# A change to a kernel

A Trainium2 kernel in raw Bass. Each change is traced through the code before it is run; then its result is given, and at the end why.

## The inputs

From the reference program:

~~~python
kernel_name = 'mk_gnn_ffn_d1_gnn_r8_d2da37'
~~~

The reference program's inputs, by name, type and shape:

~~~text
x: float32 [6250, 256]
src: int32 [200000]
dst: int32 [200000]
L0_gnn_W1: float32 [256, 256]
L0_gnn_b1: float32 [256]
L0_gnn_W2: float32 [256, 256]
L0_gnn_b2: float32 [256]
L0_gnn_W3: float32 [256, 256]
L0_gnn_b3: float32 [256]
L0_ffn_attention_mask: float32 [8, 1, 1, 512]
L0_ffn_wr: float32 [256, 1]
L0_ffn_br: float32 [1]
L0_ffn_w1: float32 [256, 1024]
L0_ffn_b1: float32 [1024]
L0_ffn_w2: float32 [1024, 256]
L0_ffn_b2: float32 [256]
~~~

## The kernel

This version passes the check below. Parts that the changes do not touch are left out, as marked.

~~~python
from contextlib import ExitStack
import math
import numpy as np
import concourse.bass as bass
from concourse import mybir
ALU = mybir.AluOpType
ACT = mybir.ActivationFunctionType
AX = mybir.AxisListType
F32 = mybir.dt.float32
F16 = mybir.dt.float16
I32 = mybir.dt.int32
RED = bass.bass_isa.ReduceOp
P = 128
D = 256
HALVES = D // P
N = 6250
TILES = -(-N // P)
NP = TILES * P
LAST = N - (TILES - 1) * P
E = 200000
EJ = 13
ET = P * EJ
# ... lines 23 to 29 stand in the diff
DWIN = TD * P // W
# ... lines 31 to 36 stand in the diff
    reach = [math.sqrt(min(d, N) / N) for d in (BASE[w], BASE[w] + WIDTH[w])]
    n = E * (reach[1] - reach[0])
    return math.ceil((n + MARGIN * math.sqrt(n)) / P)
QUOTA = [quota(w) for w in range(WN)]
DSTEPS = sum(QUOTA[:SPARSE0])
CHD = -(-DSTEPS // P)
SSTEPS = sum(QUOTA[SPARSE0:])
CHS = -(-SSTEPS // P)
# ... lines 45 to 48 left out
SFIRST = [sum(QUOTA[SPARSE0:SPARSE0 + i]) for i in range(TS + 1)]
# ... lines 50 to 58 left out
RUNS = runs_of(0, DWIN) + runs_of(SPARSE0, WN)
# ... lines 60 to 67 left out
BWIN = 16
EVACS = DWIN // W
PER_TILE = P // BWIN
ASLOTS = 3
# ... lines 72 to 77 stand in the diff
PAIRS = TILES // PAIR_TILES
BLK = 448
HID = 4 * D
HM = HID // P
# ... lines 82 to 108 stand in the diff
SPARSE_STEP = {q: sum(QUOTA[SPARSE0 + Q[p] - TD] for p in SPARSE_Q if p < q) for q in SPARSE_Q}
TILE_PAIR = [FIRST[P // W * n] // 2 for n in range(TD)] + [NPAIR]
# ... lines 111 to 121 left out
    return due
DUE = due_units()
# ... lines 124 to 130 stand in the diff
    for i, u in enumerate(table):
        out.setdefault(u, []).append(i)
# ... lines 133 to 142 stand in the diff
EXTRA_INS = by_unit(EXTRA_IN_AT)
FETCHES = by_unit(FETCH_AT)
# ... lines 145 to 147 left out
TABLES = 14 + 2 * len(RUNS)
def build(nc, x, dst_rows, edges, gw, gb, wr, br, w1, b1, w2, b2, out):
    ctx = ExitStack()
    with ctx:
# ... lines 152 to 161 left out
        small, smalli = sb("small", [P, 24]), sb("smalli", [P, 8], I32)
# ... lines 163 to 167 left out
def graph(nc, ctx, space, ones, route, small, smalli, b1_sb, br_b, x, dst_rows, edges, gw, gb, wr, br, b1, b2, turned_xn):
    def sb(name, shape, dt=F32):
        return ctx.enter_context(nc.sbuf_tensor(name, shape, dt))
    def sem(name):
        return ctx.enter_context(nc.semaphore(name))
    def dram(name, shape, dt=F32):
        return nc.dram_tensor(name, shape, dt, kind="Internal").ap()
    area_a, area_b, area_r, area_t, area_g, area_w = (space[n][:] for n in ("a", "b", "ring", "tables", "rows", "work"))
    adj = dram("adj", (TD, P, TILES * P), F16)
    lo_dram = dram("lo_dram", (WCOLS, P))
    tab_dram = dram("tab_dram", (WN, 3))
    deg_dram = dram("deg_dram", (NP, 1))
# ... lines 180 to 187 stand in the diff
    at = 5 * SBASE // 2
    high16 = area_a[:, at:at + SSTEPS * 8].bitcast(F16).rearrange("p (s n) -> p s n", n=16)
# ... lines 190 to 197 left out
    found_rows = area_g[:, 0:WCOLS * P].rearrange("p (k e) -> p k e", k=WCOLS)
    lo_row = area_g[:, WCOLS * P:WCOLS * P + WN + 1]
# ... lines 200 to 208 stand in the diff
    at = SBASE + SBASE // 2
    ohi = area_t[:, at:at + RING * WC].bitcast(F16).rearrange("p (r i n) -> p r i n", r=RING, i=2)
    olo = area_t[:, at + RING * WC:at + RING * (WC + P)].bitcast(F16).rearrange("p (r n i) -> p r n i", r=RING, i=2)
    at = TILES * P // 2
    xn = area_t[:, at:at + KC * D].rearrange("p (i d) -> p i d", i=KC)
# ... lines 214 to 220 stand in the diff
    ep = area_w[:, 0:2 * D].rearrange("p (i d) -> p i d", i=2)
    u_sb = area_w[:, 2 * D:4 * D].rearrange("p (i d) -> p i d", i=2)
    xt = area_w[:, 2 * D:4 * D].rearrange("p (i d) -> p i d", i=2)
    fresh = area_w[:, 4 * D:6 * D].rearrange("p (i f n) -> p i f n", i=2, f=HALVES)
    x_again = area_w[:, 4 * D:6 * D].rearrange("p (i d) -> p i d", i=2)
    nodes = area_b.rearrange("p (t d) -> p t d", t=TILES)
    hh = [a.bitcast(F16).rearrange("p (t d) -> p t d", t=TILES) for a in (area_a, area_b, area_a)]
    hots_area = sb("hots", [P, HOTS, P], F16)
    hots_f = hots_area[:].rearrange("p s n -> p (s n)").bitcast(F32)
    turned, zeros = hots_f[:, 0:D], hots_f[:, 2 * D:3 * D]
    junk = [hots_f[:, i:i + P].bitcast(F16) for i in (D, D + P, 5 * D, 5 * D + P)]
    absw = hots_f[:, 3 * D:5 * D].rearrange("p (k n) -> p k n", k=HALVES)
    key_s, src_s = sb("key_s", [P, CHS * P]), sb("src_s", [P, CHS * P], I32)
    gw_sb, gb_sb = sb("gw_sb", [P, 3, HALVES, D]), sb("gb_sb", [P, 3, HALVES])
    ident, ident16, ones16 = sb("ident", [P, P]), sb("ident16", [P, P], F16), sb("ones16", [P, P], F16)
    zeros16 = sb("zeros16", [P, P], F16)
    iota16, iota_two, iota_four = sb("iota16", [P, WC], F16), sb("iota_two", [P, P, 2], F16), sb("iota_four", [P, P], F16)
# ... lines 238 to 244 left out
    first_j, per_tile = sb("first_j", [P, EJ]), sb("per_tile", [P, EJ])
    before, running = sb("before", [1, P]), sb("running", [P, P])
# ... lines 247 to 252 left out
    part_f = sb("part_f", [P, 1])
    degw, degs, by_tile = sb("degw", [P, (WCOLS - 1) * W]), sb("degs", [16, TS * 8]), sb("by_tile", [TILES, P])
# ... lines 255 to 261 stand in the diff
        "p_carry", "p_tiles", "p_steps", "p_order", "p_colsum", "low_out", "table_out"))
    row_in = [sem(f"row_in{k}") for k in range(WCOLS)]
    pair_in = [sem(f"pair_in{c}") for c in range(CH)]
    x_in = [sem(f"x_in{g}") for g in range(GROUPS)]
# ... lines 266 to 272 stand in the diff
        "more_step", "more_in", "more_hot", "more_sum", "more_out", "over", "passed"))
    (agg_d, spot, g_used, part_sum, summed, turned_s, relued, product_s, hi_s, lo_s) = (sem(n) for n in (
        "dense_sum", "spot", "gathered_used", "part_sum", "summed", "tile_turned", "relued", "product", "high", "low"))
    a_stored = [sem(f"a_stored{i}") for i in range(ASLOTS)]
    a_in = [sem(f"a_in{i}") for i in range(ASLOTS + 1)]
    g_in = [sem(f"g_in{i}") for i in range(GR)]
    e_in = [sem(f"e_in{i}") for i in range(2)]
    e_scaled = sem("extra_scaled")
    rows_out = [sem(f"rows_out{l}") for l in range(3)]
    xa_in = [sem(f"xa_in{i}") for i in range(2)]
    (m_v, m_p, stat_s, root_s, norm_s, xt_t, xt_o) = (sem(n) for n in (
        "m_max", "m_all", "stat_step", "root", "xn_ready", "xn_turned", "xt_out"))
    x_added, xt_st = sem("x_added"), [sem(f"xt_stored{i}") for i in range(2)]
# ... lines 286 to 293 stand in the diff
    colsum = pw[1][:, 0, 0:D]
# ... lines 295 to 309 stand in the diff
            def done(ins, name=None):
                steps["all"] += 1
                if name:
                    steps[name] = steps["all"]
                ins.then_inc(c_dve, 1)
                dve.wait_ge(c_dve, steps["all"])
# ... lines 316 to 321 left out
            done(dve.memset(zeros16[:], 0.0))
# ... lines 323 to 329 stand in the diff
            dve.wait_ge(c_init, 2)
            done(dve.tensor_copy(ident16[:], ident[:]))
            done(dve.memset(before[:, 0:1], -1.0))
            dve.wait_ge(p_carry, 1)
            done(dve.tensor_tensor_scan(before[:, 1:P], by_rows[0:1, 0:P - 1], ident[0:1, 1:P], -1.0, ALU.max, ALU.max), "before")
            dve.wait_ge(p_carry, 2)
# ... lines 336 to 342 stand in the diff
            group_scale(1)
            falls = larger[:].rearrange("p j w -> p (j w)").bitcast(F32)[:, 0:ET - 1]
# ... lines 345 to 347 left out
            done(dve.tensor_tensor(order, order, carry, ALU.max), "order")
# ... lines 349 to 408 left out
            def turned_picks():
                for i, (c, k) in enumerate(DSPANS):
                    done(dve.tensor_scalar(span_base[:, i:i + 1], step_base[:, c:c + 1], float(-W * P * k), None, ALU.add))
                    done(dve.tensor_scalar(turned_pick[:, i, :], iota_four[:], span_base[:, i:i + 1], None, ALU.is_equal),
# ... lines 413 to 419 stand in the diff
                done(dve.tensor_tensor(excess_row[0:1], excess_row[0:1], quota_row[0:1], ALU.subtract))
# ... lines 421 to 429 left out
                done(dve.tensor_scalar(rounds_f[:, 1:2], rounds_f[:, 1:2], 1.0, None, ALU.add))
                done(dve.tensor_scalar(rounds_f[:, 0:1], rounds_f[:, 0:1], 1.0, None, ALU.max))
# ... lines 432 to 438 stand in the diff
                done(dve.tensor_reduce(small[:, 2:3], colsum, AX.X, ALU.max), "bound squared")
                done(dve.scalar_tensor_tensor(absw, gw_sb[:, 1], -1.0, gw_sb[:, 1], ALU.mult, ALU.max), "magnitudes 1")
# ... lines 441 to 458 left out
            def sum_tile(q):
# ... lines 460 to 472 left out
                dve.scalar_tensor_tensor(tile, bank(q)[:, 0:D], f, ep[:, q % 2], ALU.mult, ALU.add).then_inc(part_sum, 1)
                dve.wait_ge(part_sum, q + 1)
                dve.scalar_tensor_tensor(tile, bank(q)[:, D:2 * D], f, tile, ALU.mult, ALU.add).then_inc(summed, 1)
            def low_tile(q):
                l, t = q // TILES + 1, Q[q]
# ... lines 478 to 493 stand in the diff
                dve.tensor_reduce(small[:, 18:19], peaks, AX.X, ALU.max).then_inc(m_v, 1)
                dve.wait_ge(m_p, 1)
# ... lines 496 to 545 left out
            def upto(limit):
                for u in range(at["u"] + 1, limit + 1):
                    for q in SUMS.get(u, ()):
                        sum_tile(q)
                        if q >= 2 * TILES:
                            add_x(q)
                            if q % KC == KC - 1:
                                norm_group((q - 2 * TILES) // KC)
                    for q in LOWS.get(u, ()):
# ... lines 555 to 562 stand in the diff
            done(dve.tensor_tensor(absw, gw_sb[:, 0], gw_sb[:, 0], ALU.mult), "squares")
# ... lines 564 to 607 left out
            while j < NPAIR:
                one_hots(j)
# ... lines 610 to 616 stand in the diff
                n = len(BATCHES[b])
# ... lines 618 to 620 left out
                for i in range(n):
                    pe.transpose(ag[0][:, i * P:i * P + P], key_f[:, i], ident[:])
                    mm = pe.transpose(ag[1][:, i * P:i * P + P], slo_f[:, i], ident[:])
                mm.then_inc(batch_t, 1)
            def turn_first(g):
# ... lines 626 to 628 left out
                for f in range(HALVES):
                    mm = pe.transpose(px[:, f * P:(f + 1) * P], nodes[:, g, f * P:(f + 1) * P], ident[:])
                mm.then_inc(l_t, 1)
            def product_first(g):
                pe.wait_ge(l_o, g + 1)
# ... lines 634 to 640 stand in the diff
            def first_products(until):
# ... lines 642 to 645 left out
            def step(s):
# ... lines 647 to 653 left out
                pe.matmul(pw[v % 2][:, h, half * WC:half * WC + WC], olo[:, j % RING, :, i], ohi[:, j % RING, i],
                          start=s == FIRST[w], stop=s == FIRST[w + 1] - 1, skip_group_check=True).then_inc(used, 1)
            def pair(j):
                for s in range(2 * j, min(2 * j + 2, DSTEPS)):
                    step(s)
# ... lines 659 to 687 stand in the diff
                    if i == 0:
                        pe.matmul(bank(q), ident16[:], hh[l][:, t, :], start=True, stop=False)
                    else:
                        g = SPARSE_STEP[q] + i - 1
                        pe.wait_ge(g_in[g % GR], 16 * (g // GR + 1))
                        pe.wait_ge(spot, g + 1)
# ... lines 694 to 700 stand in the diff
            def product(q):
                l = q // TILES + 1
                pe.wait_ge(relued, q + 1)
                pe.wait_ge(lo_s, q)
                for f in range(HALVES):
                    mm = pe.matmul(ph[:, 0:D], fresh[:, q % 2, f, :], gw_sb[:, l, f, :], start=f == 0, stop=f == HALVES - 1)
                mm.then_inc(product_s, 1)
            def turn_x(i):
                if i % KC == 0:
                    pe.wait_ge(norm_s, i // KC + 1)
# ... lines 711 to 717 stand in the diff
                with pe.Fori(0, again):
                    with pe.Fori(0, inner):
                        pe.reg_add(n, n, 1)
# ... lines 721 to 730 stand in the diff
                while at["u"] < limit:
# ... lines 732 to 755 left out
            for j in range(EJ):
                pe.wait_ge(c_dve, steps[f"larger {j}"])
                for k in range(WCOLS):
                    m = P if k < WCOLS - 1 else TS
                    mm = pe.matmul(counted[0:m, k:k + 1], larger[:, j, k * P:k * P + m], ones16[:, 0:1], start=False,
# ... lines 761 to 768 left out
            for c in range(CH):
                for n_done, (i, (e, k)) in enumerate((i, s) for i, s in enumerate(SPANS) if s[0] == c):
                    pe.matmul(of_steps[:, c, :], pick[:, i], low_thr[:, k, :], start=n_done == 0, stop=False,
                              skip_group_check=True)
                mm = pe.matmul(of_steps[:, c, :], offset_f[:, c * P:c * P + P], ident[0:1, 0:2], start=False, stop=True,
# ... lines 774 to 831 left out
        def _(act):
# ... lines 833 to 853 left out
            def put_first(t):
                act.wait_ge(l_t, t + 1)
                if t:
                    act.wait_ge(l_mm, t)
# ... lines 858 to 869 stand in the diff
                    act.wait_ge(agg_d, n - ASLOTS + 1)
                    act.wait_ge(a_stored[n % ASLOTS], 16 * (n // ASLOTS))
                act.wait_ge(used, FIRST[v * W + W])
# ... lines 873 to 887 left out
            def high(q):
                l, t = q // TILES + 1, Q[q]
                act.wait_ge(product_s, q + 1)
                act.activation(hh[l][:, t, 0:D], ph[:, 0:D], ACT.Copy, scale=factor[:, l, t:t + 1]).then_inc(hi_s, 1)
# ... lines 892 to 894 left out
            def xt_out(i):
# ... lines 896 to 902 stand in the diff
                    with act.Fori(0, inner):
                        act.reg_add(n, n, 1)
# ... lines 905 to 913 stand in the diff
                    for q in TURNS.get(u, ()):
                        relu(q)
                    for q in LOWS.get(u, ()):
                        if q == TILES:
                            act.wait_ge(c_dve, steps["factors 2"])
                        high(q)
                    if u in SPILL_AT:
                        spill(SPILL_AT.index(u))
                    for q in EXTRAS.get(u, ()):
                        extra_scaled(q)
                    for i in X_TURNS.get(u, ()):
                        xt_out(i)
                    for q in SUMS.get(u, ()):
                        if q >= 2 * TILES and q % KC == KC - 1:
                            root_x((q - 2 * TILES) // KC)
                at["u"] = max(at["u"], limit)
# ... lines 930 to 941 left out
            put_first(TILES - 1)
# ... lines 943 to 949 stand in the diff
            act.wait_ge(c_dve, steps["rounds"])
# ... lines 951 to 954 left out
            act.activation(dinv, ag[0][:, 0:TILES], ACT.Sqrt, bias=one_sb[:]).then_inc(rooted, 1)
# ... lines 956 to 967 stand in the diff
            pool.wait_ge(c_init, 1)
# ... lines 969 to 971 left out
            pool.iota(thr_f[:, 0:SPARSE0], pattern=[[W, SPARSE0]], base=0, channel_multiplier=0, **small_ok).then_inc(c_pool, 1)
# ... lines 973 to 983 left out
            for a, b in RUNS:
                q, s = QUOTA[a], slice(STEP_AT[a], STEP_AT[a] + QUOTA[a] * (b - a))
                pool.iota(base_i[:, s].rearrange("p (w i) -> p w i", i=q), pattern=[[WIDTH[a], b - a], [0, q]], base=BASE[a],
                          channel_multiplier=0).then_inc(c_pool, 1)
                pool.iota(offset_f[:, s].rearrange("p (w i) -> p w i", i=q), pattern=[[0, b - a], [P, q]], base=0,
                          channel_multiplier=0, **small_ok).then_inc(c_pool, 1)
            for a, b in ((DSTEPS, SBASE), (SBASE + SSTEPS, STEPS)):
                pool.iota(base_i[:, a:b], pattern=[[0, b - a]], base=-1, channel_multiplier=0).then_inc(c_pool, 1)
# ... lines 992 to 998 stand in the diff
                pool.indirect_dma_start(found_rows[0:m, k, :], None, dst_rows.rearrange("p (j e) -> (p j) e", e=P),
                                        bass.IndirectOffsetOnAxis(tile_i[0:m, k:k + 1], 0)).then_inc(row_in[k], 16)
            pool.wait_ge(c_dve, steps["edge of each step"])
            for b in BATCHES:
                for c in b:
                    pool.indirect_dma_start(gathered[:, c].rearrange("p e i -> p (e i)"), None, edges,
                                            bass.IndirectOffsetOnAxis(step_i[:, c:c + 1], 0)).then_inc(pair_in[c], 16)
# ... lines 1006 to 1014 stand in the diff
                pool.reg_add(m, m, 1)
                pool.wait_ge(more_step, pool.snap(m))
# ... lines 1017 to 1029 stand in the diff
                with pool.Fori(0, again):
                    each(pool.memset(which, 0.0))
                    with pool.Fori(0, inner):
                        pool.reg_add(n, n, 1)
                        each(pool.tensor_copy(which_i, which))
                        moved(pool.indirect_dma_start(item, None, tab_dram, bass.IndirectOffsetOnAxis(which_i, 0)))
                        each(pool.tensor_tensor(edge, item[:, 0:1], start_of, ALU.add))
                        each(pool.tensor_scalar(edge_i, edge, float(E), None, ALU.min))
                        moved(pool.indirect_dma_start(pair_i, None, edges, bass.IndirectOffsetOnAxis(edge_i, 0)))
                        each(pool.tensor_copy(node, pair_i[:, 0:1]))
                        each(pool.tensor_tensor(node, node, item[:, 1:2], ALU.subtract))
                        each(pool.tensor_scalar(bad, node, item[:, 2:3], 16384.0, ALU.is_ge, ALU.mult))
                        each(pool.tensor_tensor(node, node, bad, ALU.add))
                        each(pool.tensor_scalar(more_hot, iota16[:, 0:P], node, None, ALU.is_equal))
                        each(pool.tensor_tensor(base_of, item[:, 1:2], part_f[:], ALU.add))
                        each(pool.tensor_copy(target_i, base_of))
                        if l >= 0:
                            moved(pool.indirect_dma_start(more_rows, None, row_dram[l],
                                                          bass.IndirectOffsetOnAxis(pair_i[:, 1:2], 0)))
                        pool.sem_inc(more_ready, 1)
# ... lines 1050 to 1056 stand in the diff
                        if l >= 0:
                            each(pool.tensor_tensor(more_old, more_old, more_sums[:, D:2 * D], ALU.add))
                        moved(pool.indirect_dma_start(target, bass.IndirectOffsetOnAxis(target_i, 0),
                                                      more_old[:, 0:width], None))
# ... lines 1061 to 1091 stand in the diff
            sp.dma_start(nodes[:, 0:KC, :], x[0:KC * P, :].rearrange("(t p) d -> p t d", p=P)).then_inc(x_in[0], 16)
            sp.dma_start(gw_sb[:, 0], gw[0].rearrange("(k p) n -> p k n", p=P)).then_inc(first_in, 16)
# ... lines 1094 to 1114 left out
            with nc.allow_non_contiguous_dma(reason="a table of ranges"):
                for i, row in enumerate((lo_row[0:1, 0:WN], thr_f[0:1], quota_row[0:1])):
                    sp.dma_start(tab_dram[:, i:i + 1].rearrange("w o -> o w"), row).then_inc(tab_out, 16)
                sp.wait_ge(deg_copied, 2)
# ... lines 1119 to 1126 stand in the diff
            sp.dma_start(by_tile[:], deg_dram.rearrange("(t p) o -> t (p o)", p=P)).then_inc(deg_back, 16)
            for g in range(GROUPS):
# ... lines 1129 to 1136 stand in the diff
                if m == 0:
                    sp.wait_ge(used, DSTEPS)
                else:
                    sp.wait_ge(agg_d, TD + m - 4 + 1)
# ... lines 1141 to 1161 left out
            def store_rows(q):
                l, t = q // TILES + 1, Q[q]
                sp.wait_ge(lo_s, q + 1)
                sp.dma_start(row_dram[l][t * P:t * P + P, :], hh[l][:, t, :]).then_inc(rows_out[l], 16)
            def store_xt(i):
                t = Q[2 * TILES + i]
                sp.wait_ge(xt_o, i + 1)
# ... lines 1169 to 1175 stand in the diff
                    sp.wait_ge(used, DSTEPS)
                    with nc.allow_non_contiguous_dma(reason="small vectors"):
                        sp.dma_start(wr_b, wr.rearrange("d o -> o d").broadcast_to([P, D])).then_inc(later_in, 16)
                    sp.dma_start(b2_b, b2.rearrange("(o d) -> o d", o=1).broadcast_to([P, D])).then_inc(later_in, 16)
# ... lines 1180 to 1191 left out
def finish(nc, space, ones, route, small, smalli, turned_xn, br_b, w1, b1_sb, w2, out):
    with ExitStack() as ctx:
        def sem(name):
            return ctx.enter_context(nc.semaphore(name))
        tables, ring, spare = space["tables"][:], space["ring"][:], space["rows"][:]
        nodes = space["b"][:].rearrange("p (t d) -> p t d", t=TILES)
        w1_sb = tables[:, 0:HALVES * HID].rearrange("p (k n) -> p k n", k=HALVES)
        at = TILES * P // 2 + KC * D + D
# ... lines 1200 to 1202 left out
        xt = space["a"][:].rearrange("p (c f n) -> p c f n", c=PAIRS, f=HALVES)
        summed = space["work"][:, 0:2 * D].rearrange("p (i d) -> p i d", i=2)
        score, tie, col, ahead, chosen, gate, real, zeros, flags = (spare[:, i * 64:i * 64 + TILES] for i in range(9))
# ... lines 1206 to 1209 left out
        psz = [ctx.enter_context(nc.psum_tensor(f"fp{i}", [P, 512], F32)) for i in range(8)]
# ... lines 1211 to 1246 left out
                def done(ins, name=None):
                    steps["all"] += 1
                    if name:
                        steps[name] = steps["all"]
                    ins.then_inc(s_v, 1)
                    dve.wait_ge(s_v, steps["all"])
# ... lines 1253 to 1375 left out
~~~

## The check

Each version is built for the chip and then run in the instruction-level simulator with its race detector on. The run must end, and the outputs must be finite and agree with the reference within bounds. A version can fail by a data race, a semaphore race, a deadlock, NaN or inf, wrong values, a read of memory that it has not written, or a refusal by the build. The simulator fills memory that was never written with NaN and refuses most reads of bytes that still belong to an earlier tile.

## Change 1, to the kernel above

~~~diff
--- before.py
+++ after.py
@@ -23,7 +23,7 @@
 ETILES = -(-E // P)
 PAD = 8191
 MARGIN = 3.9
-TD = 31
+TD = 32
 TS = TILES - TD
 W = 4
 WC = W * TILES
@@ -31,6 +31,7 @@
 WCOLS = -(-DWIN // P) + 1
 SPARSE0 = (WCOLS - 1) * P
 WN = SPARSE0 + TS
+WP = WN + WN % 2
 BASE = [W * w for w in range(SPARSE0)] + [P * (TD + i) for i in range(TS)]
 WIDTH = [W] * DWIN + [0] * (SPARSE0 - DWIN) + [P] * TS
 def quota(w):
@@ -72,6 +73,7 @@
 GR = 16
 HOTS = 24
 LAG = 2
+AHEAD = 8
 KC = 7
 GROUPS = TILES // KC
 PAIR_TILES = 7
@@ -82,27 +84,41 @@
 KEEP = max(1, int(0.5 * N)) - 1
 EPS = 1e-5
 BN = 6
-def size(t):
-    return TILES + 1 if t < TD else 1 + QUOTA[SPARSE0 + t - TD]
-def order_of(layer):
-    order, i = [], 0
-    for n in range(TD):
-        while i < TS and (n >= 2 + 3 * i // 2 if layer == 0 else n >= int(2.5 + (i + 1) * (TD - 2.5) / TS)):
-            order.append(TD + i)
-            i += 1
-        order.append(n)
-    return order + list(range(TD + i, TILES))
-ORDERS = [order_of(l) for l in range(3)]
+SPARSE_FROM = (4 * TILES + 4, 300, 300)
+SPARSE_TO = TD * TILES - 30
+PAUSE = (9, 5, 5)
+def merged(layer):
+    dense = [(t, i) for t in range(TD) for i in range(TILES)]
+    sparse = []
+    for t in range(TD, TILES):
+        sparse += [(t, i) for i in range(1 + QUOTA[SPARSE0 + t - TD])] + [None] * PAUSE[layer]
+    sparse, n, out = sparse[:-PAUSE[layer]], 0, []
+    for d, u in enumerate(dense):
+        out.append(u)
+        while n < len(sparse) and (d + 1 - SPARSE_FROM[layer]) * len(sparse) >= (n + 1) * (SPARSE_TO - SPARSE_FROM[layer]):
+            out += [sparse[n]] if sparse[n] else []
+            n += 1
+    return out
+SEQUENCES = [merged(l) for l in range(3)]
+ORDERS = [sorted(range(TILES), key=lambda t: max(n for n, u in enumerate(s) if u[0] == t)) for s in SEQUENCES]
 Q = ORDERS[0] + ORDERS[1] + ORDERS[2]
-END = [sum(size(t) for t in Q[:i + 1]) for i in range(len(Q))]
-START = [END[i] - size(Q[i]) for i in range(len(Q))]
-UNITS = END[-1]
-UNIT = [(q, i) for q in range(len(Q)) for i in range(size(Q[q]))]
-SPILL_AT = [END[0] + 15, START[TILES] + 104, START[2 * TILES] + 104]
-SUM_AT = [max(END[q], SPILL_AT[q // TILES] + 23 + 14 * (q % TILES)) if q % TILES < 4 else END[q] for q in range(len(Q))]
+UNIT = [(l * TILES + ORDERS[l].index(t), i) for l, s in enumerate(SEQUENCES) for t, i in s]
+UNITS = len(UNIT)
+START = [min(u for u, (p, i) in enumerate(UNIT) if p == q) for q in range(len(Q))]
+END = [max(u for u, (p, i) in enumerate(UNIT) if p == q) + 1 for q in range(len(Q))]
+SPILL_AT = [END[0], START[TILES] + 170, START[2 * TILES] + 170]
+OVER_AT = [SPILL_AT[0] + 45, SPILL_AT[1] + 60, SPILL_AT[2] + 60]
+def sum_units():
+    out = []
+    for q in range(len(Q)):
+        u = max(END[q], OVER_AT[q // TILES] + 14)
+        out.append(max(u, out[-1] + 15) if q % TILES else u)
+    return out
+SUM_AT = sum_units()
 TURN_AT = [u + 12 for u in SUM_AT]
 PROD_AT = [u + 26 for u in SUM_AT]
-EXTRA_AT = [max(START[q], SPILL_AT[q // TILES]) for q in range(len(Q))]
+EXTRA_IN_AT = [OVER_AT[q // TILES] if q % TILES < 2 else SUM_AT[q - 2] + 1 for q in range(len(Q))]
+EXTRA_AT = [min(max(EXTRA_IN_AT[q] + 10, SUM_AT[q] - 12), SUM_AT[q]) for q in range(len(Q))]
 DENSE_Q = [q for q in range(len(Q)) if Q[q] < TD]
 SPARSE_Q = [q for q in range(len(Q)) if Q[q] >= TD]
 DENSE_NO = {q: d for d, q in enumerate(DENSE_Q)}
@@ -124,7 +140,6 @@
 EARLY_PAIRS = 6
 DINV_PAIR = 46
 MEASURE_AT = PROD_AT[TILES - 1] + 1
-EXTRA_IN_AT = [SPILL_AT[q // TILES] if q % TILES < 2 else SUM_AT[q - 2] + 1 for q in range(len(Q))]
 FETCH_AT = [DUE[-1]] + [END[DENSE_Q[TD + m - 4]] for m in range(1, 2 * TD)]
 def by_unit(table):
     out = {}
@@ -133,10 +148,24 @@
     return out
 SUMS = by_unit(SUM_AT)
 LOWS = by_unit(PROD_AT[:2 * TILES])
-SPOTS = {max(START[SPARSE_Q[0]] - 40, 0): [SPARSE_Q[0]]}
-for p, q in zip(SPARSE_Q, SPARSE_Q[1:]):
-    SPOTS.setdefault(max(START[q] - 40, END[p]), []).append(q)
-TURN_X_AT = [END[2 * TILES + i // KC * KC + KC - 1] + 50 + 4 * (i % KC) for i in range(TILES)]
+STEP_UNIT = [u for u, (q, i) in enumerate(UNIT) if Q[q] >= TD and i]
+STEP_TILE = [SFIRST[Q[q] - TD] + i - 1 for q, i in UNIT if Q[q] >= TD and i]
+SPOTS = by_unit([u - 60 for u in STEP_UNIT])
+TURN_X_AT = [SUM_AT[2 * TILES + i // KC * KC + KC - 1] + 85 + 5 * (i % KC) for i in range(TILES)]
+def bank_table():
+    banks, before, last, d = [], [], {}, 0
+    for q in sorted(range(len(Q)), key=START.__getitem__):
+        if Q[q] >= TD:
+            b = 2
+        elif q < TILES:
+            b = 2 if Q[q] == 2 else (Q[q] + (Q[q] > 2)) % 2
+        else:
+            b, d = (3, 4, 5, 0, 1)[d % 5], d + 1
+        banks.append((q, b))
+        before.append((q, last.get(b, -1)))
+        last[b] = q
+    return dict(banks), dict(before)
+BANK, BANK_BEFORE = bank_table()
 TURNS = by_unit(TURN_AT[:2 * TILES])
 EXTRAS = by_unit(EXTRA_AT)
 X_TURNS = by_unit(TURN_X_AT)
@@ -180,8 +209,8 @@
     extra = [dram(f"extra{l}", (NP, D)) for l in range(3)]
     row_dram = [dram(f"row_dram{l}", (NP, 2 * D), F16) for l in range(3)]
     rows = area_a[:, 0:ET]
-    larger = area_a[:, ET:ET + EJ * WN // 2].bitcast(F16).rearrange("p (j w) -> p j w", j=EJ)
-    at = ET + EJ * WN // 2
+    larger = area_a[:, ET:ET + EJ * WP // 2].bitcast(F16).rearrange("p (j w) -> p j w", j=EJ)
+    at = ET + EJ * WP // 2
     base_i = area_a[:, at:at + STEPS].bitcast(I32)
     thr_f = area_a[:, at + STEPS:at + STEPS + WN]
     ge = area_a[:, 0:5 * SBASE // 2].bitcast(F16).rearrange("p (r s) -> p r s", r=5)
@@ -200,9 +229,18 @@
     quota_row = area_g[:, WCOLS * P + WN + 1:WCOLS * P + 2 * WN + 1]
     excess_row = area_t[:, STEPS + 2 * D:STEPS + 2 * D + WN]
     slots = [area_g[:, i * D:i * D + D].bitcast(F16) for i in range(GR)]
-    more_rows, more_old = area_g[:, 0:D].bitcast(F16), area_g[:, D:2 * D]
-    more_sums, more_hot = area_g[:, 2 * D:4 * D], area_g[:, 4 * D:4 * D + P // 2].bitcast(F16)
-    more, more_i = area_g[:, 5 * D:5 * D + 16], area_g[:, 5 * D + 16:5 * D + 24].bitcast(I32)
+    def more_area(l):
+        return area_g if l < 1 else area_t[:, TILES * P // 2:]
+    def rows_of(l):
+        return more_area(l)[:, 0:D].bitcast(F16)
+    def old_of(l):
+        return more_area(l)[:, D:2 * D]
+    def sums_of(l):
+        return more_area(l)[:, 2 * D:4 * D]
+    def spot_of(l):
+        return more_area(l)[:, 4 * D:4 * D + P // 2].bitcast(F16)
+    def items_of(l):
+        return more_area(l)[:, 5 * D:5 * D + 16], more_area(l)[:, 5 * D + 16:5 * D + 24].bitcast(I32)
     offset_f, bias_rows = area_t[0:1, 0:STEPS], area_t[:, STEPS:STEPS + 2 * D].rearrange("p (l d) -> p l d", l=2)
     key = area_t[:, 0:SBASE]
     slo = area_t[:, SBASE:SBASE + SBASE // 2].bitcast(F16)
@@ -214,7 +252,7 @@
     wr_b, b2_b, b3_b = (area_t[:, at + KC * D + i * D:at + KC * D + i * D + D] for i in range(3))
     tiles16 = [area_r[:, i * at:i * at + at].bitcast(F16).rearrange("p (k d) -> p k d", k=TILES) for i in range(ASLOTS)]
     tiles16.append(area_t[:, 0:at].bitcast(F16).rearrange("p (k d) -> p k d", k=TILES))
-    SLOT_OF = (3, 1, 2, 0)
+    SLOT_OF = (3,) + tuple((TD - 4 + m) % ASLOTS for m in range(1, 4))
     hi_i = area_w[:, 0:2 * D].bitcast(I32).rearrange("p (c e) -> p c e", c=BATCH)
     key_f = area_w[:, 2 * D:4 * D].rearrange("p (c e) -> p c e", c=BATCH)
     slo_f = area_w[:, 4 * D:6 * D].rearrange("p (c e) -> p c e", c=BATCH)
@@ -255,7 +293,7 @@
     rounds_f, rounds_i = sb("rounds_f", [1, 4]), sb("rounds_i", [1, 2], I32)
     eps_sb, one_sb = sb("eps", [P, 1]), sb("one", [P, 1])
     carry, order = small[:, 0:1], small[:, 1:2]
-    thr16 = area_w[:, 0:WN // 2].bitcast(F16)
+    thr16 = area_w[:, 0:WP // 2].bitcast(F16)
     (c_init, c_pool, c_dve, first_in, weights_in, later_in, rows_in) = (sem(n) for n in (
         "c_init", "c_pool", "c_dve", "first_weights_in", "weights_in", "later_in", "rows_in"))
     (p_carry, p_tiles, p_steps, p_order, p_sum, low_out, tab_out) = (sem(n) for n in (
@@ -266,7 +304,8 @@
     (batch_t, counted_s, deg_ready, deg_copied, deg_out, deg_in, deg_back, deg_turned, rooted) = (sem(n) for n in (
         "batch_turned", "steps_counted", "degrees_ready", "degrees_copied", "degrees_out", "degrees_in", "degrees_back",
         "degrees_turned", "rooted"))
-    (hot, used, evac, stored_s) = (sem(n) for n in ("hot", "used", "evac", "zeros_stored"))
+    (hot, used, evac, looped, stored_0, stored_s) = (sem(n) for n in (
+        "hot", "used", "evac", "loops_added", "zeros_stored_first", "zeros_stored"))
     (moment, l_rec, l_n, l_t, l_o, l_mm, l_h, hi_1, lo_1) = (sem(n) for n in (
         "moment", "l_reciprocal", "l_normed", "l_turned", "l_stationary", "l_product", "l_h", "high_first", "low_first"))
     (more_step, more_in, more_ready, more_sum, more_out, over, passed) = (sem(n) for n in (
@@ -286,8 +325,11 @@
     def ps(name, shape):
         return ctx.enter_context(nc.psum_tensor(name, shape, F32))
     pw = [ps(f"pw{i}", [P, 2, 512]) for i in range(2)]
-    ag = [ps(f"ag{i}", [P, 512]) for i in range(2)]
-    px, ph = ps("px", [P, 512]), ps("ph", [P, 512])
+    ag = [ps(f"ag{i}", [P, 512]) for i in range(3)]
+    both = ps("both", [P, 2 * D])
+    px, ph = both[:, 0:D], both[:, D:2 * D]
+    ph_first, px_again = ag[2][:, 0:D], pw[1][:, 1, 0:D]
+    spilled = [both[:], pw[1][:, 1, :], pw[1][:, 1, :]]
     by_rows = pw[0][:, 0, :]
     counted = pw[0][:, 1, 0:WCOLS]
     of_steps = pw[0][:, 1, 64:64 + 2 * CH].rearrange("p (c i) -> p c i", i=2)
@@ -295,15 +337,7 @@
     disorder = pw[1][:, 1, 0:1]
     steps = {"all": 0}
     def bank(q):
-        if q < TILES:
-            return ag[q % 2][:]
-        return (pw[0][:, 0, :], pw[0][:, 1, :], ag[0][:], ag[1][:])[(q - TILES) % 4]
-    def bank_free(q):
-        if q < TILES:
-            return q - 1
-        return max(q - 3, TILES if q - TILES in (2, 3) else 0)
-    def sums_before(q):
-        return sum(1 for d in DENSE_Q if d < q)
+        return (ag[0][:], ag[1][:], ag[2][:], pw[0][:, 0, :], pw[0][:, 1, :], pw[1][:, 0, :])[BANK[q]]
     with nc.Block() as block:
         @block.vector
         def _(dve):
@@ -323,7 +357,7 @@
             done(dve.memset(zeros, 0.0), "zeros")
             done(dve.memset(ones16[:], 1.0), "ones")
             dve.wait_ge(c_pool, 2)
-            done(dve.tensor_copy(thr16, thr_f))
+            done(dve.tensor_copy(thr16[:, 0:WN], thr_f))
             dve.wait_ge(rows_in, 16)
             done(dve.tensor_reduce(per_tile[:], rows.rearrange("p (j e) -> p j e", j=EJ), AX.X, ALU.max))
             done(dve.tensor_tensor_scan(first_j[:], per_tile[:], per_tile[:], -1.0, ALU.max, ALU.max), "row ends")
@@ -336,7 +370,7 @@
             done(dve.tensor_copy(carry, by_rows[:, P:P + 1]))
             done(dve.tensor_scalar(per_tile[:], first_j[:], carry, None, ALU.max))
             for j in range(EJ):
-                done(dve.tensor_scalar(larger[:, j, :], thr16, per_tile[:, j:j + 1], None, ALU.is_gt), f"larger {j}")
+                done(dve.tensor_scalar(larger[:, j, 0:WN], thr16[:, 0:WN], per_tile[:, j:j + 1], None, ALU.is_gt), f"larger {j}")
             dve.wait_ge(p_tiles, 1)
             done(dve.tensor_copy(tile_i[:], counted), "tile of each window")
             group_scale(0)
@@ -413,7 +447,7 @@
                          "turned picks")
             def count_rounds():
                 dve.wait_ge(low_out, 32)
-                dve.wait_ge(c_pool, TABLES + len(RUNS) + 1)
+                dve.wait_ge(c_pool, TABLES + len(RUNS) + (DWIN < SPARSE0))
                 lo, following = lo_row[0:1, 0:WN], lo_row[0:1, 1:WN + 1]
                 done(dve.memset(lo_row[0:1, WN:WN + 1], float(E)))
                 done(dve.tensor_tensor(excess_row[0:1], following, lo, ALU.subtract))
@@ -432,7 +466,8 @@
                 done(dve.tensor_copy(rounds_i[:], rounds_f[:, 0:2]))
                 done(dve.tensor_tensor(lo, lo, quota_row[0:1], ALU.add))
                 done(dve.memset(quota_row[0:1, 0:DWIN], float(W)))
-                done(dve.memset(quota_row[0:1, DWIN:SPARSE0], 0.0))
+                if DWIN < SPARSE0:
+                    done(dve.memset(quota_row[0:1, DWIN:SPARSE0], 0.0))
                 done(dve.memset(quota_row[0:1, SPARSE0:WN], float(P)), "rounds")
             def bounds():
                 dve.wait_ge(p_sum, 1)
@@ -478,16 +513,15 @@
                 dve.wait_ge(hi_s, q + 1)
                 dve.scalar_tensor_tensor(hh[l][:, t, D:2 * D], ph[:, 0:D], factor[:, l, t:t + 1], hh[l][:, t, 0:D],
                                          ALU.mult, ALU.subtract).then_inc(lo_s, 1)
-            def spots(q):
-                t = Q[q]
-                if q == SPARSE_Q[0]:
-                    dve.wait_ge(stored_s, 48)
-                for i in range(QUOTA[SPARSE0 + t - TD]):
-                    g, s = SPARSE_STEP[q] + i, SFIRST[t - TD] + i
-                    if g >= HOTS:
-                        dve.wait_ge(g_used, g - HOTS + 1)
-                    dve.tensor_scalar(hots_area[:, g % HOTS, :], iota16[:, 0:P], key_s[:, s:s + 1], None,
-                                      ALU.is_equal).then_inc(spot, 1)
+            def spot_step(g):
+                if g == 0:
+                    dve.wait_ge(stored_0, 16)
+                    dve.wait_ge(stored_s, 32)
+                if g >= HOTS:
+                    dve.wait_ge(g_used, g - HOTS + 1)
+                s = STEP_TILE[g]
+                dve.tensor_scalar(hots_area[:, g % HOTS, :], iota16[:, 0:P], key_s[:, s:s + 1], None,
+                                  ALU.is_equal).then_inc(spot, 1)
             def measure():
                 dve.wait_ge(lo_s, TILES)
                 done(dve.tensor_reduce(peaks, hh[1][:, :, 0:D], AX.X, ALU.max, apply_absolute_value=True))
@@ -555,8 +589,8 @@
                         low_tile(q)
                     if u == MEASURE_AT:
                         measure()
-                    for q in SPOTS.get(u, ()):
-                        spots(q)
+                    for g in SPOTS.get(u, ()):
+                        spot_step(g)
                 at["u"] = max(at["u"], limit)
             group_scale(2)
             dve.wait_ge(first_in, 16)
@@ -610,7 +644,7 @@
                 if j >= LAG:
                     upto(DUE[j - LAG])
                 j += 1
-            upto(UNITS)
+            upto(UNITS + 300)
         @block.tensor
         def _(pe):
             def turn_batch(b):
@@ -634,7 +668,7 @@
                 if g:
                     pe.wait_ge(l_h, g)
                 for f in range(HALVES):
-                    mm = pe.matmul(ph[:, 0:D], turned[:, f * P:(f + 1) * P], gw_sb[:, 0, f, :], start=f == 0,
+                    mm = pe.matmul(ph_first, turned[:, f * P:(f + 1) * P], gw_sb[:, 0, f, :], start=f == 0,
                                    stop=f == HALVES - 1)
                 mm.then_inc(l_mm, 1)
             first = {"g": 0}
@@ -659,29 +693,25 @@
             def unit(u):
                 q, i = UNIT[u]
                 l, t = q // TILES, Q[q]
-                if i == 0 and bank_free(q) > 0:
-                    pe.wait_ge(summed, bank_free(q))
+                if i == 0 and BANK_BEFORE[q] >= 0:
+                    pe.wait_ge(summed, BANK_BEFORE[q] + 1)
                 if t < TD:
                     if i == 0:
                         if l == 0:
-                            pe.wait_ge(evac, PER_TILE * (t + 1))
+                            pe.wait_ge(looped, t + 1)
                         else:
                             m = DENSE_NO[q] - TD
                             pe.wait_ge(a_in[SLOT_OF[m % 4]], 16 * (m // 4 + 1))
                     a = tiles16[t % ASLOTS if l == 0 else SLOT_OF[(DENSE_NO[q] - TD) % 4]]
                     first_of_layer = q % TILES == 0
-                    if i == TILES:
-                        k, weights = t, ident16[:]
-                    else:
-                        k = ORDERS[l - 1][i] if l and first_of_layer else i
-                        weights = a[:, k, :]
-                    if first_of_layer and i < TILES:
+                    k = ORDERS[l - 1][i] if l and first_of_layer else i
+                    if first_of_layer:
                         if l == 0:
                             pe.wait_ge(lo_1, k + 1)
                         else:
                             pe.wait_ge(lo_s, (l - 1) * TILES + i + 1)
-                    mm = pe.matmul(bank(q), weights, hh[l][:, k, :], start=i == 0, stop=i == TILES)
-                    if i == TILES:
+                    mm = pe.matmul(bank(q), a[:, k, :], hh[l][:, k, :], start=i == 0, stop=i == TILES - 1)
+                    if i == TILES - 1:
                         mm.then_inc(agg_d, 1)
                 else:
                     n = QUOTA[SPARSE0 + t - TD]
@@ -694,7 +724,7 @@
                         pe.matmul(bank(q), hots_area[:, g % HOTS, :], slots[g % GR], start=False, stop=i == n).then_inc(g_used, 1)
             def turn_tile(q):
                 pe.wait_ge(summed, q + 1)
-                pe.wait_ge(relued, q)
+                pe.wait_ge(lo_s, q)
                 for f in range(HALVES):
                     mm = pe.transpose(px[:, f * P:(f + 1) * P], u_sb[:, q % 2, f * P:(f + 1) * P], ident[:])
                 mm.then_inc(turned_s, 1)
@@ -711,7 +741,7 @@
                 if i >= 2:
                     pe.wait_ge(xt_o, i - 1)
                 for f in range(HALVES):
-                    mm = pe.transpose((px, ph)[i % 2][:, f * P:(f + 1) * P], xn[:, i % KC, f * P:(f + 1) * P], ident[:])
+                    mm = pe.transpose((px, px_again)[i % 2][:, f * P:(f + 1) * P], xn[:, i % KC, f * P:(f + 1) * P], ident[:])
                 mm.then_inc(xt_t, 1)
             again, inner, n = (pe.alloc_register(r) for r in ("rounds_left", "windows_left", "windows_summed"))
             def spill(l):
@@ -721,10 +751,10 @@
                         pe.wait_ge(more_ready, pe.snap(n))
                         pe.sem_inc(passed, 1)
                         if l < 0:
-                            mm = pe.matmul(ag[0][:, 300:301], more_hot, ones16[:, 0:1], start=True, stop=True,
+                            mm = pe.matmul(ag[0][:, 300:301], spot_of(l), ones16[:, 0:1], start=True, stop=True,
                                            skip_group_check=True)
                         else:
-                            mm = pe.matmul(ph[:], more_hot, more_rows, start=True, stop=True, skip_group_check=True)
+                            mm = pe.matmul(spilled[l], spot_of(l), rows_of(l), start=True, stop=True, skip_group_check=True)
                         mm.then_inc(more_sum, 1)
             at = {"u": 0, "turn": 0, "product": 0, "x": 0}
             def units(limit):
@@ -858,12 +888,9 @@
                 act.activation(turned, px[:, 0:D], ACT.Copy).then_inc(l_o, 1)
             def out_first(t):
                 act.wait_ge(l_mm, t + 1)
-                act.activation(nodes[:, t], ph[:, 0:D], ACT.Copy).then_inc(l_h, 1)
+                act.activation(nodes[:, t], ph_first, ACT.Copy).then_inc(l_h, 1)
             def high_first(t):
                 act.activation(hh[0][:, t, 0:D], nodes[:, t], ACT.Copy, scale=factor[:, 0, t:t + 1]).then_inc(hi_1, 1)
-            def zero_extra(l):
-                act.dma_start(extra[l].rearrange("(t p) d -> p t d", p=P),
-                              zeros.unsqueeze(1).broadcast_to([P, TILES, D])).then_inc(stored_s, 16)
             def evac_group(v):
                 n = v // PER_TILE
                 if v % PER_TILE == 0 and n >= ASLOTS:
@@ -896,7 +923,7 @@
                 act.wait_ge(xt_t, i + 1)
                 if i >= 2:
                     act.wait_ge(xt_st[i % 2], 16 * (i // 2))
-                act.activation(xt[:, i % 2], (px, ph)[i % 2][:, 0:D], ACT.Copy).then_inc(xt_o, 1)
+                act.activation(xt[:, i % 2], (px, px_again)[i % 2][:, 0:D], ACT.Copy).then_inc(xt_o, 1)
             again, inner, n = (act.alloc_register(r) for r in ("rounds_left", "windows_left", "windows_summed"))
             def spill(l):
                 with act.Fori(0, again):
@@ -905,9 +932,9 @@
                         act.wait_ge(more_sum, act.snap(n))
                         act.sem_inc(passed, 1)
                         if l < 0:
-                            act.activation(more_sums[:, 0:1], ag[0][:, 300:301], ACT.Copy).then_inc(more_out, 1)
+                            act.activation(sums_of(l)[:, 0:1], ag[0][:, 300:301], ACT.Copy).then_inc(more_out, 1)
                         else:
-                            act.activation(more_sums, ph[:], ACT.Copy).then_inc(more_out, 1)
+                            act.activation(sums_of(l), spilled[l], ACT.Copy).then_inc(more_out, 1)
             at = {"u": -1}
             def upto(limit):
                 for u in range(at["u"] + 1, limit + 1):
@@ -943,7 +970,8 @@
             out_first(TILES - 1)
             act.wait_ge(c_dve, steps["bound squared"])
             act.activation(small[:, 7:8], small[:, 2:3], ACT.Sqrt, scale=D * 1.01 ** 2).then_inc(rooted, 1)
-            zero_extra(0)
+            act.dma_start(extra[0].rearrange("(t p) d -> p t d", p=P),
+                          zeros.unsqueeze(1).broadcast_to([P, TILES, D])).then_inc(stored_0, 16)
             act.wait_ge(deg_ready, 1)
             act.activation(degw[:], ag[1][:, 0:(WCOLS - 1) * W], ACT.Copy).then_inc(deg_copied, 1)
             act.activation(degs[:], ag[1][0:16, 64:64 + TS * 8], ACT.Copy).then_inc(deg_copied, 1)
@@ -956,12 +984,10 @@
             act.wait_ge(c_dve, steps["factors 0"])
             for t in range(TILES):
                 high_first(t)
-            zero_extra(1)
-            zero_extra(2)
             for v in range(EVACS):
                 upto(DUE[(FIRST[v * W + W] - 1) // 2 - 1])
                 evac_group(v)
-            upto(UNITS + 200)
+            upto(UNITS + 300)
         @block.gpsimd
         def _(pool):
             pool.memset(ident[:], 0.0).then_inc(c_init, 1)
@@ -992,7 +1018,8 @@
                 pool.iota(offset_f[:, a:b], pattern=[[0, b - a]], base=0, channel_multiplier=0, **small_ok).then_inc(c_pool, 1)
             for a, b in RUNS:
                 pool.memset(quota_row[0:1, a:b], float(P * QUOTA[a])).then_inc(c_pool, 1)
-            pool.memset(quota_row[0:1, DWIN:SPARSE0], 1.0e6).then_inc(c_pool, 1)
+            if DWIN < SPARSE0:
+                pool.memset(quota_row[0:1, DWIN:SPARSE0], 1.0e6).then_inc(c_pool, 1)
             pool.wait_ge(c_dve, steps["tile of each window"])
             for k in range(WCOLS):
                 m = P if k < WCOLS - 1 else TS
@@ -1006,9 +1033,8 @@
             pool.wait_ge(c_dve, steps["rounds"])
             again, inner, n, m = (pool.alloc_register(r) for r in (
                 "rounds_left", "windows_left", "windows_fetched", "steps_done"))
-            fetched = pool.alloc_register("rows_fetched")
             pool.reg_load([again, inner], rounds_i[0:1, 0:2])
-            for r in (n, m, fetched):
+            for r in (n, m):
                 pool.reg_mov(r, 0)
             def each(ins):
                 ins.then_inc(more_step, 1)
@@ -1017,13 +1043,15 @@
                 pool.sem_inc(passed, 1)
             def moved(ins):
                 ins.then_inc(more_in, 16)
-                pool.reg_add(fetched, fetched, 16)
-                pool.wait_ge(more_in, pool.snap(fetched))
+                pool.wait_ge(more_in, 16)
+                pool.inc_swdge_sem([more_in], [16], mode="sub")
                 pool.sem_inc(passed, 1)
-            start_of, which, edge, node, base_of, bad = (more[:, i:i + 1] for i in range(6))
-            item = more[:, 8:11]
-            which_i, edge_i, pair_i, target_i = more_i[:, 0:1], more_i[:, 1:2], more_i[:, 2:4], more_i[:, 4:5]
             def spill(l):
+                more, more_i = items_of(l)
+                more_rows, more_old, more_sums, more_hot = rows_of(l), old_of(l), sums_of(l), spot_of(l)
+                start_of, which, edge, node, base_of, bad = (more[:, i:i + 1] for i in range(6))
+                item = more[:, 8:11]
+                which_i, edge_i, pair_i, target_i = more_i[:, 0:1], more_i[:, 1:2], more_i[:, 2:4], more_i[:, 4:5]
                 width = 1 if l < 0 else D
                 target = deg_dram if l < 0 else extra[l]
                 each(pool.tensor_copy(start_of, part_f[:]))
@@ -1050,7 +1078,7 @@
                         pool.wait_ge(more_out, pool.snap(n))
                         pool.sem_inc(passed, 1)
                         if l < 0:
-                            pool.wait_ge(deg_out, 48)
+                            pool.wait_ge(deg_out, 48 if DWIN % P else 32)
                         moved(pool.indirect_dma_start(more_old[:, 0:width], None, target,
                                                       bass.IndirectOffsetOnAxis(target_i, 0)))
                         each(pool.tensor_tensor(more_old[:, 0:width], more_old[:, 0:width], more_sums[:, 0:width], ALU.add))
@@ -1061,31 +1089,43 @@
                         each(pool.tensor_scalar(which, which, 1.0, None, ALU.add))
                     each(pool.tensor_scalar(start_of, start_of, float(P), None, ALU.add))
                 pool.sem_inc(over, 1)
-            def fetch_rows(q):
-                l, t = q // TILES, Q[q]
-                for i in range(QUOTA[SPARSE0 + t - TD]):
-                    g, s = SPARSE_STEP[q] + i, SFIRST[t - TD] + i
-                    if g >= GR:
-                        pool.wait_ge(g_used, g - GR + 1)
-                    pool.indirect_dma_start(slots[g % GR], None, row_dram[l],
-                                            bass.IndirectOffsetOnAxis(src_s[:, s:s + 1], 0)).then_inc(g_in[g % GR], 16)
+            def fetch_row(g):
+                if g >= GR:
+                    pool.wait_ge(g_used, g - GR + 1)
+                s = STEP_TILE[g]
+                pool.indirect_dma_start(slots[g % GR], None, row_dram[g // SSTEPS],
+                                        bass.IndirectOffsetOnAxis(src_s[:, s:s + 1], 0)).then_inc(g_in[g % GR], 16)
+            def add_loops(n):
+                pool.wait_ge(evac, PER_TILE * (n + 1))
+                a = tiles16[n % ASLOTS][:, n, :]
+                pool.tensor_tensor(a, a, ident16[:], ALU.add).then_inc(looped, 1)
             pool.wait_ge(tab_out, 48)
             spill(-1)
+            add_loops(0)
             pool.wait_ge(rows_out[0], 16 * GROUPS)
-            pool.wait_ge(stored_s, 48)
+            pool.wait_ge(stored_0, 16)
             spill(0)
-            for q in SPARSE_Q[:TS]:
-                fetch_rows(q)
-            pool.wait_ge(rows_out[1], 16 * TILES)
-            spill(1)
-            pool.wait_ge(m_v, 1)
-            pool.partition_all_reduce(small[:, 19:20], small[:, 18:19], P, RED.max).then_inc(m_p, 1)
-            for q in SPARSE_Q[TS:2 * TS]:
-                fetch_rows(q)
-            pool.wait_ge(rows_out[2], 16 * TILES)
-            spill(2)
-            for q in SPARSE_Q[2 * TS:]:
-                fetch_rows(q)
+            n_looped = 1
+            for g in range(SSTEPS):
+                while n_looped < TD and START[DENSE_Q[n_looped]] <= (STEP_UNIT[g - GR] + 40 if g >= GR else START[DENSE_Q[1]]):
+                    add_loops(n_looped)
+                    n_looped += 1
+                fetch_row(g)
+            while n_looped < TD:
+                add_loops(n_looped)
+                n_looped += 1
+            for l in range(1, 3):
+                pool.wait_ge(rows_out[l], 16 * TILES)
+                for g in range(l * SSTEPS, l * SSTEPS + AHEAD):
+                    fetch_row(g)
+                if l == 1:
+                    pool.wait_ge(stored_s, 32)
+                spill(l)
+                if l == 1:
+                    pool.wait_ge(m_v, 1)
+                    pool.partition_all_reduce(small[:, 19:20], small[:, 18:19], P, RED.max).then_inc(m_p, 1)
+                for g in range(l * SSTEPS + AHEAD, (l + 1) * SSTEPS):
+                    fetch_row(g)
         @block.sync
         def _(sp):
             sp.dma_start(rows, dst_rows).then_inc(rows_in, 16)
@@ -1119,8 +1159,9 @@
                 whole = DWIN // P
                 sp.dma_start(deg_dram[0:whole * P * W].rearrange("(k p r) o -> p k (r o)", p=P, r=W),
                              degw[:, 0:whole * W].rearrange("p (k r) -> p k r", r=W)).then_inc(deg_out, 16)
-                sp.dma_start(deg_dram[whole * P * W:TD * P].rearrange("(p r) o -> p (r o)", r=W),
-                             degw[0:DWIN - whole * P, whole * W:whole * W + W]).then_inc(deg_out, 16)
+                if DWIN > whole * P:
+                    sp.dma_start(deg_dram[whole * P * W:TD * P].rearrange("(p r) o -> p (r o)", r=W),
+                                 degw[0:DWIN - whole * P, whole * W:whole * W + W]).then_inc(deg_out, 16)
                 sp.dma_start(deg_dram[TD * P:NP].rearrange("(t h l) o -> h t (l o)", h=16, l=8),
                              degs[:].rearrange("h (t l) -> h t l", l=8)).then_inc(deg_out, 16)
             sp.wait_ge(over, 1)
@@ -1129,8 +1170,11 @@
                 sp.wait_ge(lo_1, g * KC + KC)
                 sp.dma_start(row_dram[0][g * KC * P:(g + 1) * KC * P, :].rearrange("(t p) d -> p t d", p=P),
                              hh[0][:, g * KC:(g + 1) * KC, :]).then_inc(rows_out[0], 16)
+            for l in range(1, 3):
+                sp.dma_start(extra[l].rearrange("(t p) d -> p t d", p=P),
+                             zeros.unsqueeze(1).broadcast_to([P, TILES, D])).then_inc(stored_s, 16)
             def store_tile(n):
-                sp.wait_ge(evac, PER_TILE * (n + 1))
+                sp.wait_ge(looped, n + 1)
                 sp.dma_start(adj[n], tiles16[n % ASLOTS].rearrange("p k d -> p (k d)")).then_inc(a_stored[n % ASLOTS], 16)
             def fetch_tile(m):
                 n = m % TD
@@ -1169,7 +1213,7 @@
                 c, at = t // PAIR_TILES, t % PAIR_TILES * P
                 sp.dma_start(turned_xn[c, :, :, at:at + P], xt[:, i % 2].rearrange("p (f n) -> p f n", f=HALVES)).then_inc(
                     xt_st[i % 2], 16)
-            for u in range(UNITS + 200):
+            for u in range(UNITS + 300):
                 for n in STORES.get(u, ()):
                     store_tile(n)
                 if u == FETCH_AT[0]:
~~~

### Trace

**Step 1, hunks in order.**
- `TD` becomes 32, so `TS`=17, `DWIN`=1024, `WCOLS`=9, `SPARSE0`=1024, `WN`=1041, and the new `WP`=1042.
- `AHEAD`=8 is added. Dense and sparse units are merged into `SEQUENCES`, and the `SPILL_AT`, `OVER_AT`, `SUM_AT` and `EXTRA` tables change.
- `SPOTS` becomes per step, and `BANK`/`BANK_BEFORE` are new.
- `larger` and `thr16` are padded to `WP`.
- The spill scratch depends on the layer: `area_g` for l<1, `area_t` from column 3136 for l>=1.
- `SLOT_OF` is computed.
- Semaphores `looped` and `stored_0` are new.
- PSUM: `ag` has three banks. `px` and `ph` share the bank `both`, and `ph_first`, `px_again` and `spilled` are new.
- Empty ranges are guarded in `count_rounds`, in the pool memset and in the degree stores.
- The self loop leaves the PE unit (`i == TILES`) and becomes `add_loops` on pool.
- `turn_tile` waits on `lo_s`.
- `moved` subtracts 16 instead of counting up.
- Pool fetch order is new, and `extra` 1 and 2 are zeroed by sp. Tails become `UNITS + 300`.

**Step 2, sizes.** In `area_a`, `ET`=1664, `larger` takes 13*521=6773, `STEPS` is about 2560 and `thr_f` is 1041. The end is near 12038, inside hh's 49*256=12544. `quota_row` ends at 1152+2083=3235, below the 4096 of the slots. Each fp16 row of `larger` has 1042 elements, and PE reads 1024:1041 for k=8, all written by `larger[:, j, 0:WN]`. PSUM is 4+3+1=8 banks.

**Step 3, empty ranges.** `DWIN == SPARSE0`, so the memset of zero width is skipped and `TABLES + len(RUNS) + (DWIN < SPARSE0)` drops by one to match. Could the iota over `(DSTEPS, SBASE)` be empty? Summing quotas by threshold gives 1024+776+159+65+34+21+14+71, about 2164, against 17*128=2176, so it is not empty. `deg_out` receives 2 DMAs, 32, and the wait is `48 if DWIN % P else 32`.

**Step 4, self loops.** `add_loops(n)` waits `evac` 8(n+1), adds `ident16` to `tiles16[n % 3][:, n, :]`, and increments `looped`. PE waits `looped, t + 1`, and so does `store_tile`. The stored `adj` therefore holds the loop for layers 1 and 2, and every dense group still has start at 0 and stop at 48. Both operands are SBUF, legal for pool. `ident16` was written before `steps["rounds"]`, on which pool has waited. ACT reuse of a slot waits for `agg_d` and `a_stored`.

**Step 5, does pool order deadlock?** Loop 0 precedes `spill(0)`, and PE needs `looped` 1 to reach unit 49, the spill. Loop 1 precedes fetch 0. Before fetch 16, loops with START <= STEP_UNIT[0]+40 are done. STEP_UNIT[0] is about 205, giving tiles 2 to 4. Their `evac` needs PE only before about 245. There are about 331 sparse steps; entries with pauses number about 492 over 1334 dense units, one per 2.7 dense, so steps lie about 3.7 units apart. Sixteen steps span about 59 units, more than 40, so no loop waits for a step not yet fetched. In the middle of the layer the spacing is the same, and the closing `while` covers the last tile.

**Step 6, hot slots.** `spot_step(g)` runs 60 units ahead and waits `g_used, g - HOTS + 1`. 24 steps span about 89 units in layer 0 and about 93 later, both above 60. The first write over `zeros` waits `stored_0` 16 and `stored_s` 32, whose two DMAs sp issues before its loop.

**Step 7, banks of the sums.** Layer 0: tile 0 in bank 0, tile 1 in bank 1, tile 2 in bank 2, tile 3 in bank 0 at unit 147. Tile 0 is summed at 49+45+14=108. Sparse bank 2 starts near 200, after tile 2's sum at 147. `ph_first` is also `ag[2]`; PE has waited `lo_1` 49 in tile 0, after ACT's last `out_first`. Layer 1 uses 3,4,5,0,1: the sixth tile starts at +245, its bank is summed at +244. Consecutive sparse tiles are six entries apart, about 17 units, against a sum pushed at most about 15. That is narrow but ordered. Old users of `pw` are closed by PE's wait for `looped` 32.

**Step 8, the shared bank `both`.** PE writing `px` while DVE or ACT reads `ph` would be a collision by bank and quadrant, which the Trainium skill's PSUM page says hardware reports rather than arbitrates. `turn_tile(q)` waits `lo_s, q`, and `low_tile` follows `hi_s`, so both readers of `ph` have finished. `product` waits `relued, q + 1`, so `px` has been read. TURN of q+1 is at least SUM+27, after PROD at SUM+26, so no cycle arises. `turn_x` alternates `both` and `pw[1][:, 1]`, two banks. `spill(0)` writes `both` at unit 49; the first turn follows `summed` 1, hence `over`, hence `more_out`.

**Step 9, spill in layers 1 and 2.** The scratch covers 3136 to 4440 in `area_t`, beside `tiles16[3]` (0:3136) and inside `xn` (3136:4928). `xn` is written only after sums of layer 2, which need the extras after `over`. The prefetched eight rows stay in `area_g`, untouched. They wait at most for `g_used` = l*SSTEPS-8, already met. `measure` blocks DVE near +27 until pool finishes `spill(1)`, which PE enters at +170. PE's units up to there need `lo_s` 49, layer 0 sums and the `a_in` of the fetched tiles, all earlier.

**Step 10, slots of fetched tiles.** `SLOT_OF` is (3,2,0,1). Fetch m=1 waits `agg_d` 30, tile 29, slot 29%3=2. m=2 takes 0, m=3 takes 1, m=4 takes slot 3 after `agg_d` 33. These match.

**Step 11, `moved`.** Pool waits 16, subtracts 16, then issues the next DMA. Could the next wait see the stale 16? The sole waiter and issuer is pool, one outstanding DMA at a time, and the wait for the full 16 means all increments have arrived. How `inc_swdge_sem` itself is ordered the Trainium skill does not say; nothing printed makes a second writer concurrent with it.

**Step 12, removed names.** `bank_free`, `sums_before` and `size` are deleted; every printed use is changed too. The waits in `sum_tile`, and `due_units`, are left out.

**Step 13, weighing.** No place gives a failure. The riskiest new access is the PE write of `px` in the bank where DVE reads `ph`, closed by `pe.wait_ge(lo_s, q)`. Remaining doubts are the subtracting semaphore and the narrow bank 2 interval. The forecast is a pass.

Verdict before the run: it passes the check (chance of passing: 73 in 100).

### Result

The version passed the check. It also gave the right result on a Trainium2 chip.

## Why change 1 passed

A near version deadlocked:

~~~text
DeadlockException: Deadlock detected!
simulate(): machine quiescent with 9 timeline(s) still parked — deadlock:
  Core 0: PE waits for DVE, DVE waits for ACT, ACT waits for PE.
  The program has branches, so an instruction said to be still to come may never run.
  Core 0: PE is stuck at I-16886 (Matmult, kernel.py:719): summed (Sem185) is 55 and must be >= 56. DVE I-6169 (TensorScalarPtr, kernel.py:510) would add 1, but comes 4 instructions after I-6161, where DVE is stuck; 91 more instructions would add to it.
[cut]
~~~

From that version to this one:

~~~diff
--- before.py
+++ after.py
@@ -85,5 +85,5 @@
 EPS = 1e-5
 BN = 6
-SPARSE_FROM = (4 * TILES + 4, 230, 230)
+SPARSE_FROM = (4 * TILES + 4, 300, 300)
 SPARSE_TO = TD * TILES - 30
 PAUSE = (9, 5, 5)
@@ -107,10 +107,10 @@
 START = [min(u for u, (p, i) in enumerate(UNIT) if p == q) for q in range(len(Q))]
 END = [max(u for u, (p, i) in enumerate(UNIT) if p == q) + 1 for q in range(len(Q))]
-SPILL_AT = [END[0], START[TILES] + 185, START[2 * TILES] + 185]
-OVER_AT = [SPILL_AT[0] + 45, SPILL_AT[1] + 70, SPILL_AT[2] + 70]
+SPILL_AT = [END[0], START[TILES] + 170, START[2 * TILES] + 170]
+OVER_AT = [SPILL_AT[0] + 45, SPILL_AT[1] + 60, SPILL_AT[2] + 60]
 def sum_units():
     out = []
     for q in range(len(Q)):
-        u = max(END[q], OVER_AT[q // TILES] + 16)
+        u = max(END[q], OVER_AT[q // TILES] + 14)
         out.append(max(u, out[-1] + 15) if q % TILES else u)
     return out
~~~

The weak spot is reuse of sparse bank 2 (`if Q[q] >= TD: b = 2`), guarded by `pe.wait_ge(summed, BANK_BEFORE[q] + 1)`. The rule comes from the code: whatever DVE must finish before that sum may not need PE work placed after the next sparse start.

In the near version layer 1's sums begin at 185+70+16=271 and step by at least 15. With sparse work from 230, the first sparse tile ends near unit 323 as seventh in the order, q=55, so its sum falls at 361. The next sparse tile starts near 342 and waits for `summed` 56, as the message prints. DVE still has the low half of q=53 at 331+26=357, whose turn PE issues at 343, after the blocked start. That gives PE on DVE, DVE on ACT, ACT on PE. That I-6161 is this low half is inferred from the tables, since the message does not name it; the three-way wait itself is printed.

Here sums start at 170+60+14=244 and sparse work at 300. The first sparse tile ends near 390 as q=56, where the spacing no longer delays it: `max(END[q], OVER_AT[q // TILES] + 14)` followed by `max(u, out[-1] + 15)` gives about 390. The next sparse start is near 407. The simulator pass and the chip run are separate results; both were good.

The trace in hindsight. The forecast was right. Step 7 decided it: it recounted the bank table and compared the roughly 17-unit gap between sparse tiles with the delay of a sum. Six entries at about 2.9 dense units do give 17. Its "pushed at most about 15" was asserted and not derived, and step 13 ranked the shared bank `both` above this place, though it kept the "narrow bank 2 interval" as a doubt. The near version shows that interval was the real danger. Step 5's 1334 dense units should be 1338 (`SPARSE_TO` 1538 less 200), which leaves its spacing at about 2.7. The result settles, for this run, the doubt about `inc_swdge_sem` in step 11. Step 12 rested on `sum_tile` and `due_units`, which are left out.

To carry over. When a static schedule reuses a PSUM bank, compare each reuse's unit with the delayed unit of the bank's previous sum, and check whether anything queued before that sum needs PE work placed after the reuse.
